# A change to a kernel

A Trainium2 kernel in raw Bass. Each change is traced through the code before it is run; then its result is given, and at the end why.

## The inputs

From the reference program:

~~~python
kernel_name = 'mk_adj_resnorm_d2_adj_256_1ca573'
~~~

The reference program's inputs, by name, type and shape:

~~~text
x: float32 [8, 2048, 256]
adj: float32 [8, 2048, 2048]
L0_gnn_weight: float32 [256, 256]
L0_gnn_bias: float32 [256]
L1_gnn_epsilon: float32 []
L1_gnn_W1: float32 [256, 1024]
L1_gnn_b1: float32 [1024]
L1_gnn_rms_weight: float32 [1024]
L1_gnn_W2: float32 [1024, 256]
L1_gnn_b2: float32 [256]
~~~

## The kernel

This version passes the check below. Parts that the changes do not touch are left out, as marked.

~~~python
from contextlib import ExitStack
import concourse.bass as bass
from concourse import mybir
F32 = mybir.dt.float32
F32R = mybir.dt.float32r
ALU = mybir.AluOpType
ACT = mybir.ActivationFunctionType
P = 128
QUADS = 4
QP = P // QUADS
LN_EPS = 1e-5
DEG_EPS = 1e-5
RMS_EPS = 1e-6
FILL = 2
def build(nc, x, adj, w0, bias0, eps, w1, b1, rms_w, w2, b2, y):
    B, N, D = x.shape
    H = w1.shape[1]
    NT = N // P
    CH = 512
    NJ = N // CH
    TPC = CH // P
    DK = D // P
    HK = H // P
    QW = N // QUADS
    UT = 2
    UPC = NT // UT
    UNITS = 2 * NJ * UPC
    RING = 3
    assert D == 256 and QW == CH and UPC == 8 and TPC == QUADS and DK == 2
# ... lines 30 to 34 left out
    agg_scratch = nc.dram_tensor("agg_scratch", [B * NJ, P, DK * CH], F32)
    x1_scratch = nc.dram_tensor("x1_scratch", [B * NJ, P, TPC * D], F32)
    with ExitStack() as both:
        def keep(name, shape, dt=F32):
            return both.enter_context(nc.sbuf_tensor(name, shape, dt))
        def keep_sem(name):
            return both.enter_context(nc.semaphore(name))
# ... lines 42 to 46 left out
        w1s = in_at("w1s", [P, 2, DK, H], 0, F32R)
        w2s = in_at("w2s", [P, HK, 2, D], 2, F32R)
        agg_raw = in_at("agg_raw", [P, 2, DK, CH], 4)
        agg_in = in_at("agg_in", [P, 2, 2, DK, CH], 14, F32R)
        x1_offset = nc.sbuf_base
        x1 = keep("x1", [P, 2 * TPC, D])
# ... lines 53 to 55 left out
        agg = keep("agg", [P, 2, DK, CH], F32R)
        agg_rows = nc.alloc_sbuf_tensor_at("agg_rows", [P, QUADS, CH], F32, offset=agg_offset)
# ... lines 58 to 62 left out
        psum = [both.enter_context(nc.psum_tensor(f"bank{i}", [P, CH], F32)) for i in range(8)]
        shared = locals()
        aggregate(nc, shared)
        dense(nc, shared)
POOL_UNITS = ((1, 3, 5, 7), (1, 3), (3,), (2, 5), (3, 7), (2, 6), (2, 6), (1, 3, 6))
DVE_SUMS = (13,)
PART_TILES = 8
LATE_TILES = 2
FOLD_AT = (7, 2)
DEG_AT = (7, 5)
PART_AT = {(5, 2): [0], (5, 4): [1], (5, 6): [2], (6, 0): [3], (6, 2): [4], (6, 4): [5], (6, 6): [6], (7, 0): [7]}
NODE_LOAD_AT = {(1, 4): [8], (1, 7): [9], (2, 3): [10], (2, 6): [11], (3, 2): [12], (3, 5): [13], (4, 1): [14], (4, 4): [15]}
NODE_SUM_AT = {(1, 7): [8], (2, 3): [9], (2, 6): [10], (3, 2): [11], (3, 5): [12], (4, 1): [13], (4, 4): [14], (4, 7): [15]}
T_AT = {(5, 2): [0], (5, 4): [1], (5, 6): [2], (6, 0): [3], (6, 2): [4], (6, 4): [5], (6, 6): [6], (7, 0): [7],
        (7, 2): [8], (7, 5): [9], (8, 0): [10], (8, 2): [11], (8, 4): [12], (8, 7): [13]}
LATE_T_AT = {(1, 1): [14], (1, 4): [15]}
# ... lines 79 to 88 stand in the diff
X1_FEAT_AT = {(3, 3): [0], (3, 4): [1], (3, 5): [2], (3, 6): [3], (4, 2): [4], (4, 3): [5], (4, 6): [6], (4, 7): [7]}
def aggregate(nc, g):
    B, N, D, NT, CH, NJ, TPC, DK, UT, UPC, UNITS, RING = (
        g[k] for k in ("B", "N", "D", "NT", "CH", "NJ", "TPC", "DK", "UT", "UPC", "UNITS", "RING"))
    adj_rows, adj_nodes, x_rows, x_pairs, agg_scratch, x1_scratch = (
        g[k] for k in ("adj_rows", "adj_nodes", "x_rows", "x_pairs", "agg_scratch", "x1_scratch"))
    ident, psum, at, w1s, w2s, x1, x1_rows, sum_rows, agg_raw, agg, agg_rows = (
        g[k] for k in ("ident", "psum", "at", "w1s", "w2s", "x1", "x1_rows", "sum_rows", "agg_raw", "agg", "agg_rows"))
    b1_sb, rms_sb, agg_stored, agg_here, w_ready = (
        g[k] for k in ("b1_sb", "rms_sb", "agg_stored", "agg_here", "w_ready"))
    last_batch = B - 1
    CPB = 2 * NJ
    LU = NJ * UPC
    XS = 4
    X1S = 2 * TPC
    PAIRS = NT // UT
    with ExitStack() as ctx:
        def sb(name, shape, dt=F32):
            return ctx.enter_context(nc.sbuf_tensor(name, shape, dt))
        def sem(name):
            return ctx.enter_context(nc.semaphore(name))
        feat_offset = nc.sbuf_base
        feat = sb("feat", [P, NT, 2, D], F32R)
        unit_hi = sb("unit_hi", [P, RING, UT * CH], F32R)
        unit_lo = sb("unit_lo", [P, RING, UT * CH], F32R)
        w0s = sb("w0s", [P, DK, 2, D], F32R)
        fold = sb("fold", [P, P])
        bias = sb("bias", [P, D])
        eps_sb = sb("eps_sb", [P, 1])
        third = sb("third", [P, QUADS, CH])
        x_in = third[:, 0:2, :].rearrange("p q (s d) -> p (q s) d", d=D)
        part = sb("part", [P, NT, QUADS])
        sums = sb("sums", [P, NT])
        deg = sb("deg", [P, NT])
        dinv = sb("dinv", [P, NT])
        minus_half = sb("minus_half", [P, NT])
        wait_here = sb("wait_here", [P, 1])
        ln_eps = sb("ln_eps", [P, TPC])
        stats = sb("stats", [P, 6])
        mean_var = sb("mean_var", [P, TPC, 2])
        var_eps = sb("var_eps", [P, TPC])
        rstd = sb("rstd", [P, TPC])
        w0_in = sum_rows[:, 0:DK * D].rearrange("p (k d) -> p k d", d=D)
# ... lines 132 to 138 stand in the diff
                                             offset=feat_offset + i * QUADS * CH * 4)[:, :, :] for i in range(4)]
        feat_x = nc.alloc_sbuf_tensor_at("feat_x", [P, NT, 2, D], F32, offset=feat_offset)
        places = [third[:, :, :], x1_rows[:, :, :], agg_rows[:, :, :], *feat_rows,
                  sum_rows[:, :].rearrange("p (q f) -> p q f", q=QUADS)]
# ... lines 143 to 149 stand in the diff
        sum_rows_in = sem("sum_rows_in")
        x_loaded = [sem(f"x_loaded{s}") for s in range(XS)]
        x_pair_in = [sem(f"x_pair_in{p}") for p in range(PAIRS)]
        consts_in = sem("consts_in")
        pool_consts = sem("pool_consts")
        w0_hi = sem("w0_hi")
        w0_ready = sem("w0_ready")
        act_summed = sem("act_summed")
        dve_summed = sem("dve_summed")
        node_summed = sem("node_summed")
        transposed = sem("transposed")
        sums_folded = sem("sums_folded")
        deg_ready = sem("deg_ready")
        dinv_ready = sem("dinv_ready")
# ... lines 164 to 166 left out
        unit_free = sem("unit_free")
# ... lines 168 to 170 left out
        agg_lo = sem("agg_lo")
        w_in = sem("w_in")
        w_hi = sem("w_hi")
        y_ready = sem("y_ready")
        biased = sem("biased")
        summed = sem("summed")
        stats_done = sem("stats_done")
        var_ready = sem("var_ready")
        veps_ready = sem("veps_ready")
        rstd_ready = sem("rstd_ready")
        x1_ready = sem("x1_ready")
        x1_stored = [sem(f"x1_stored{h}") for h in range(2)]
        eps_added = sem("eps_added")
        block = ctx.enter_context(nc.Block())
        def over_batches(eng, body):
# ... lines 186 to 192 stand in the diff
            c, u = unit_of(b, slot_c, slot_u)
            j = c % NJ
            return at[:, UT * u:UT * u + UT, j * CH:(j + 1) * CH]
        def ring_view(ring, b, c, u):
            return ring[:, (b * UNITS + c * UPC + u) % RING, :].rearrange("p (t n) -> p t n", t=UT)
        def pool_splits(c, u):
            return u in POOL_UNITS[c]
        def pool_units(n):
            return sum(pool_splits(v // UPC, v % UPC) for v in range(n))
        POOL_TOTAL = pool_units(UNITS)
        def wait_lo(eng, b, n):
            p = pool_units(n)
            if n - p:
                eng.wait_ge(dve_lo, b * (UNITS - POOL_TOTAL) + n - p)
            if p:
                eng.wait_ge(pool_lo, b * POOL_TOTAL + p)
# ... lines 209 to 218 left out
            assert s == place_of(k, True) and k == max(n for n in range(NT) if FIRST_PLACES[n] == s)
            assert k == max(n for n in range(NT) if LATER_PLACES[n] == s)
            return rows_in[s], (FIRST_PLACES.count(s) + b * LATER_PLACES.count(s)) * 16 * QUADS
        def x_here(b, t):
            return x_loaded[t % XS], (b * (NT // XS) + t // XS + 1) * 16 * QUADS
        def rows_view(k, first):
            return places[place_of(k, first)]
        ACT_TILES = NT - len(DVE_SUMS)
        def first_sums(k):
            d = sum(n <= k for n in DVE_SUMS)
            if k in DVE_SUMS:
                return dve_summed, d
            return act_summed, k + 1 - d
# ... lines 232 to 239 stand in the diff
                return [u - 5]
            if c == 2 and u == 0:
                return [TPC - 1]
# ... lines 243 to 249 stand in the diff
                return [u - 4]
            if 2 <= c < NJ and 3 <= u < 7:
# ... lines 252 to 267 stand in the diff
                return [NJ - 1]
            return []
        @block.sync
        def _(sp):
            sp.dma_start(w0_in, g["w0"].rearrange("(k p) d -> p k d", p=P)).then_inc(consts_in, 16)
            sp.dma_start(bias[:, :], g["bias0"].to_broadcast([P, D])).then_inc(consts_in, 16)
            sp.dma_start(eps_sb[:, :], g["eps"].to_broadcast([P, 1])).then_inc(consts_in, 16)
            with nc.allow_non_contiguous_dma(reason="a hidden unit's bias and weight go to its partition"):
                sp.dma_start(b1_sb[:, :], g["b1"].rearrange("(h p) -> p h", p=P)).then_inc(consts_in, 16)
                sp.dma_start(rms_sb[:, :], g["rms_w"].rearrange("(h p) -> p h", p=P)).then_inc(consts_in, 16)
            def wait_all(*waits):
                for semaphore, value in waits:
                    sp.wait_ge(semaphore, value)
# ... lines 281 to 286 left out
            def load_first(k):
                before = max((n for n in range(k) if place_of(n, True) == place_of(k, True)), default=None)
                if place_of(k, True) == SUM_PLACE and before is None:
                    load_rows(0, k, True, (w0_ready, 1))
                elif before is None:
# ... lines 292 to 294 left out
            def load_later(b, k):
                s = place_of(k, False)
                before = max((n for n in range(k) if place_of(n, False) == s), default=None)
                if before is not None and before < PART_TILES:
                    load_rows(b + 1, k, False, (transposed, (b + 1) * NT + before + 1), later_sums(b + 1, before))
                elif before is not None:
# ... lines 301 to 322 left out
            def load_x(b, t):
                src = [x_rows[b, t, q] for q in range(QUADS)]
                if t < XS:
# ... lines 326 to 328 left out
                else:
                    wait_all((summed, b * NT + t - XS + 2))
                for q in range(QUADS):
                    sp.dma_start(x_in[QP * q:QP * (q + 1), t % XS, :], src[q]).then_inc(x_loaded[t % XS], 16)
# ... lines 333 to 345 left out
            def body(b, is_last):
                for c in range(1, CPB + 1):
                    for u in range(UPC):
                        if (c, u) == (1, 0):
                            for t in range(XS):
                                load_x(b, t)
                        for t in (NODE_LOAD_AT if b else FIRST_NODE_LOAD_AT).get((c, u), []) if not is_last else []:
                            load_nodes(b, t)
                        for t in scaled_at(b, c, u):
                            if t + XS < NT:
                                load_x(b, t + XS)
# ... lines 357 to 360 left out
                        for k in ROWS_AT.get((c, u), []):
                            load_later(b, k)
                        for p in X_PAIR_AT.get((c, u), []):
                            load_x_pair(b + 1, p, (unit_free, b * UNITS + (CPB - 1) * UPC + p + 1 + RING))
                if is_last:
                    load_for_dense()
            def load_for_dense():
# ... lines 368 to 373 left out
                wait_lo(sp, last_batch, LU + (NJ - 1) * UPC + 3)
# ... lines 375 to 383 left out
        def _(act):
# ... lines 385 to 396 left out
            def sum_part(b, k):
                act.wait_ge(*rows_here(b + 1, k, False))
                act.wait_ge(act_summed, ACT_TILES + b * PART_TILES + k)
                for q in range(QUADS):
                    last = act.activation(y_ps[q][:, :], rows_view(k, False)[:, q, :], ACT.Copy,
# ... lines 402 to 407 left out
            def split_x(b, t):
# ... lines 409 to 412 left out
                act.wait_ge(x_pair_in[t // UT], (b + 1) * 16 * QUADS)
                act.activation(feat[:, t, 0, :], feat_x[:, t, 1, :], ACT.Copy,
                               scale=dinv[:, t:t + 1]).then_inc(feat_hi, 1)
            def split_x1(b, t):
                act.wait_ge(unit_free, b * UNITS + LU - UPC + t // UT + 1 + RING)
                act.wait_ge(x1_ready, b * NT + t + 1)
                act.copy(feat[:, t, 0, :], x1[:, t % X1S, :]).then_inc(feat_hi, 1)
            def split_unit(b, c, u):
                chunk, part_of = unit_of(b, c, u)
                if chunk < NJ and part_of == 0:
                    act.wait_ge(transposed, b * NT + TPC * (chunk + 1))
                if c >= NJ and u == 0:
                    act.wait_ge(eps_added, b * NJ + c - NJ + 1)
# ... lines 426 to 432 stand in the diff
                        act.wait_ge(agg_stored[p], (b * (NJ // 2) + 1) * 16)
                elif c <= NJ:
                    act.wait_ge(y_ready, b * NT + TPC * c)
                elif c > NJ + 1:
# ... lines 437 to 445 stand in the diff
                act.dma_start(agg_scratch[b * NJ + (c - NJ)],
                              agg_rows[:, DK * (c % 2):DK * (c % 2 + 1), :].rearrange("p k n -> p (k n)"))\
                    .then_inc(agg_stored[c % 2], 16)
            for stored in agg_stored:
                act.sem_inc(stored, 16)
            act.wait_ge(consts_in, 5 * 16)
            act.copy(w0s[:, :, 0, :], w0_in).then_inc(w0_hi, 1)
            def sum_tiles(*tiles):
                for k in tiles:
                    sum_first(k)
            def split_group(g):
                for t in range(TPC * g, TPC * (g + 1)):
                    split_x(0, t)
            def slots(*numbers):
                for n in numbers:
                    split_unit(0, n // UPC, n % UPC)
            sum_tiles(0, 1, 2, 3)
            split_group(0)
            slots(0, 1)
            sum_tiles(4, 5, 6, 7)
            split_group(1)
            slots(2, 3)
            sum_tiles(8)
            slots(4)
            sum_tiles(9)
            slots(5)
            sum_tiles(10)
            slots(6)
            sum_tiles(11)
            slots(7)
# ... lines 476 to 486 stand in the diff
                        split_x(b, t)
                split_unit(b, c % CPB, u)
            def body(b, is_last):
                for c in range(1, CPB):
# ... lines 491 to 498 stand in the diff
                            for t in range(UT * p, UT * (p + 1)):
                                split_x1(b, t)
                        split_unit(b, c, u)
                        if not is_last:
                            for p in X_FEAT_AT.get((c, u), []):
                                for t in range(UT * p, UT * (p + 1)):
                                    split_x(b + 1, t)
                            for k in PART_AT.get((c, u), []):
                                sum_part(b, k)
                            for t in (NODE_SUM_AT if b else FIRST_NODE_SUM_AT).get((c, u), []):
                                sum_nodes(b, t)
                        elif c == CPB - 1 and u == 2:
                            act.wait_ge(w_in, 2 * 16)
                            wait_lo(act, b, LU + (NJ - 1) * UPC + 2)
                            act.copy(w1s[:, 0, :, :], w1_in).then_inc(w_hi, 1)
                            act.copy(w2s[:, :, 0, :], w2_in).then_inc(w_hi, 1)
                if is_last:
                    split_agg(b, CPB - 1)
                    store_agg(b, CPB - 1)
                    return
                for u in range(UPC):
                    if u == 2:
                        split_agg(b, CPB - 1)
                    if u == 3:
                        store_agg(b, CPB - 1)
                    unit(b + 1, CPB, u)
            over_batches(act, body)
        @block.gpsimd
        def _(pool):
# ... lines 528 to 540 left out
            def split_unit(b, c, u):
                pool.wait_ge(hi_ready, b * UNITS + c * UPC + u + 1)
                pool.tensor_tensor(ring_view(unit_lo, b, c, u), at_unit(b, c, u),
                                   ring_view(unit_hi, b, c, u).bitcast(F32), ALU.subtract).then_inc(pool_lo, 1)
            def invert(b):
                pool.wait_ge(deg_ready, b + NJ + 1)
                pool.tensor_tensor(dinv[:, :], deg[:, :], minus_half[:, :], ALU.pow).then_inc(dinv_ready, 1)
            def add_bias(b, t):
                pool.wait_ge(*x_here(b, t))
                pool.tensor_tensor(x_in[:, t % XS, :], x_in[:, t % XS, :], bias[:, :], ALU.add).then_inc(biased, 1)
            def find_rstd(b, j):
                pool.wait_ge(var_ready, b * NJ + j + 1)
                pool.tensor_tensor(var_eps[:, :], mean_var[:, :, 1], ln_eps[:, :], ALU.add).then_inc(veps_ready, 1)
                pool.wait_ge(veps_ready, b * NJ + j + 1)
                pool.tensor_tensor(rstd[:, :], var_eps[:, :], minus_half[:, 0:TPC], ALU.pow).then_inc(rstd_ready, 1)
            def invert_group(g):
                tiles = slice(TPC * g, TPC * (g + 1))
                pool.wait_ge(deg_ready, g + 1)
                pool.tensor_tensor(dinv[:, tiles], deg[:, tiles], minus_half[:, tiles], ALU.pow).then_inc(dinv_ready, 1)
            def slots(first, end):
                for n in range(first, end):
                    if pool_splits(n // UPC, n % UPC):
                        split_unit(0, n // UPC, n % UPC)
            invert_group(0)
            slots(0, 2)
# ... lines 566 to 573 stand in the diff
                        if (c, u) == DEG_AT and not is_last:
                            invert(b)
                        for j in normalised_at(b, c, u):
# ... lines 577 to 583 stand in the diff
                        split_unit(b + 1, 0, u)
            over_batches(pool, body)
        @block.vector
        def _(dve):
            dve.sem_inc(summed, 1)
            dve.sem_inc(agg_lo, 2)
            def transpose_rows(b, k, first):
                if k < NT - LATE_TILES:
                    dve.wait_ge(*rows_here(b, k, first))
                else:
                    dve.wait_ge(*late_rows_here(b, k))
                if b == 0 and k >= NT - LATE_TILES:
                    dve.wait_ge(act_summed, ACT_TILES)
                src = rows_view(k, first).rearrange("p q (t c) -> p q t c", c=QP)
# ... lines 598 to 605 left out
            def split_x(b, t):
                dve.wait_ge(feat_hi, b * 2 * NT + t + 1)
                dve.scalar_tensor_tensor(feat[:, t, 1, :], feat_x[:, t, 1, :], dinv[:, t:t + 1],
# ... lines 609 to 614 left out
            def split_unit(b, c, u):
                if pool_splits(c, u):
                    return
                dve.wait_ge(hi_ready, b * UNITS + c * UPC + u + 1)
                dve.tensor_tensor(ring_view(unit_lo, b, c, u), at_unit(b, c, u),
                                  ring_view(unit_hi, b, c, u).bitcast(F32), ALU.subtract).then_inc(dve_lo, 1)
            def find_group(g):
                dve.wait_ge(sums_folded, g + 1)
                tiles = slice(TPC * g, TPC * (g + 1))
                folded = fold_ps[:, TPC * g * QUADS:TPC * (g + 1) * QUADS].rearrange("p (t q) -> p t q", q=QUADS)
                for q in range(QUADS):
                    rows = slice(q * QP, (q + 1) * QP)
                    last = dve.tensor_scalar(deg[rows, tiles], folded[rows, :, q], DEG_EPS, None, op0=ALU.add)
                last.then_inc(deg_ready, 1)
            def find_deg(b, tiles):
                dve.wait_ge(sums_folded, b + NJ)
                folded = fold_ps[:, 0:tiles * QUADS].rearrange("p (t q) -> p t q", q=QUADS)
                for q in range(QUADS):
                    rows = slice(q * QP, (q + 1) * QP)
                    last = dve.tensor_scalar(deg[rows, 0:tiles], folded[rows, :, q], DEG_EPS, None, op0=ALU.add)
                if tiles < NT:
                    dve.wait_ge(node_summed, b * NODE_TILES)
                    last = dve.tensor_scalar(deg[:, tiles:NT], sums[:, tiles:NT], DEG_EPS, None, op0=ALU.add)
                last.then_inc(deg_ready, 1)
            def split_agg(b, c):
                if c >= NJ:
# ... lines 641 to 647 stand in the diff
            dve.tensor_tensor(w0s[:, :, 1, :], w0_in, w0s[:, :, 0, :].bitcast(F32), ALU.subtract)\
                .then_inc(w0_ready, 1)
            def transpose_tiles(*tiles):
                for k in tiles:
                    sum_first(k)
                    transpose_rows(0, k, True)
            def split_group(g):
                for t in range(TPC * g, TPC * (g + 1)):
                    split_x(0, t)
            def slots(*numbers):
                for n in numbers:
                    split_unit(0, n // UPC, n % UPC)
            transpose_tiles(0, 1, 2, 3)
            find_group(0)
            split_group(0)
            slots(0, 1)
            transpose_tiles(4, 5, 6, 7)
            find_group(1)
            split_group(1)
            slots(2, 3)
            transpose_tiles(8)
            slots(4)
            transpose_tiles(9)
            slots(5)
            transpose_tiles(10)
            slots(6)
            transpose_tiles(11)
            slots(7)
            find_group(2)
# ... lines 677 to 687 stand in the diff
                        split_x(b, t)
                split_unit(b, c % CPB, u)
            def body(b, is_last):
                def add_up(t):
                    if t == X1S or t == X1S + TPC:
                        h = (t - X1S) // TPC
                        dve.wait_ge(x1_stored[h], (b * (NJ // 2) + 1) * 16)
                    if t == 0:
                        dve.wait_ge(transposed, (b + 1) * NT)
                    if t >= X1S:
# ... lines 698 to 705 stand in the diff
                    dve.wait_ge(stats_done, b * NT + t + 1)
                    dve.memset(wait_here[:, :], 0.0)
                    last = dve.bn_aggr(mean_var[:, t % TPC, :], stats[:, :])
                    if t % TPC == TPC - 1:
                        last.then_inc(var_ready, 1)
                def normalise(j):
                    dve.wait_ge(rstd_ready, b * NJ + j + 1)
                    for i in range(TPC):
                        t = TPC * j + i
# ... lines 715 to 721 stand in the diff
                    first = TPC * j * step
                    diags = flat[:, first:first + tiles * step].rearrange("p (t w) -> p t w", w=step)[:, :, 0:P]
                    last = dve.scalar_tensor_tensor(diags, ident[:, :].unsqueeze(1).to_broadcast([P, tiles, P]),
                                                    eps_sb[:, 0:1], diags, op0=ALU.mult, op1=ALU.add)
                    if tiles < TPC:
                        t = TPC * j + tiles
                        diag = at[:, t, t * P:(t + 1) * P]
                        last = dve.scalar_tensor_tensor(diag, ident[:, :], eps_sb[:, 0:1], diag, op0=ALU.mult,
                                                        op1=ALU.add)
                    last.then_inc(eps_added, 1)
                def later_rows(k):
                    if k % TPC == 0:
                        wait_lo(dve, b, LU + UPC * (k // TPC + 1))
                    transpose_rows(b + 1, k, False)
                for c in range(1, CPB):
# ... lines 737 to 746 stand in the diff
                            normalise(i)
                        for p in X1_FEAT_AT.get((c, u), []):
                            for t in range(UT * p, UT * (p + 1)):
                                split_x1(b, t)
                        split_unit(b, c, u)
                        for k in (LATE_T_AT if b else FIRST_LATE_T_AT).get((c, u), []):
                            transpose_rows(b, k, False)
                        if not is_last:
                            if (c, u) == DEG_AT:
                                find_deg(b + 1, PART_TILES)
                            for p in X_FEAT_AT.get((c, u), []):
                                for t in range(UT * p, UT * (p + 1)):
                                    split_x(b + 1, t)
                            for k in T_AT.get((c, u), []):
                                later_rows(k)
                        elif c == CPB - 1 and u == 4:
# ... lines 763 to 768 left out
                if is_last:
                    split_agg(b, CPB - 1)
                    return
                for u in range(UPC):
                    if u == 2:
                        split_agg(b, CPB - 1)
                    unit(b + 1, CPB, u)
                    for k in T_AT.get((CPB, u), []):
# ... lines 777 to 779 left out
        def _(pe):
            pe.sem_inc(unit_free, RING)
# ... lines 782 to 784 left out
                pe.matmul(fold_ps[:, 0:tiles * QUADS], fold[:, :], part[:, 0:tiles, :].rearrange("p t q -> p (t q)"),
                          start=True, stop=True).then_inc(sums_folded, 1)
            def fold_group(g):
                pe.wait_ge(*first_sums(max(k for k in range(TPC * (g + 1)) if k not in DVE_SUMS)))
                if any(k < TPC * (g + 1) for k in DVE_SUMS):
                    pe.wait_ge(dve_summed, sum(k < TPC * (g + 1) for k in DVE_SUMS))
                tiles = slice(TPC * g, TPC * (g + 1))
                pe.matmul(fold_ps[:, TPC * g * QUADS:TPC * (g + 1) * QUADS], fold[:, :],
                          part[:, tiles, :].rearrange("p t q -> p (t q)"), start=True, stop=True)\
                    .then_inc(sums_folded, 1)
            def body(b, is_last):
                def times_w(j):
                    pe.wait_ge(agg_hi, b * NJ + j + 1)
# ... lines 798 to 833 stand in the diff
                                for part_of in range(2):
                                    pe.matmul(outs[ob], feat[:, t, part_of, ob * P:(ob + 1) * P], hi[:, tt, :],
                                              start=(t == 0 and part_of == 0), stop=False)
                        n = c * UPC + u + 1
                        if pool_splits(c, u):
                            pe.wait_ge(pool_lo, b * POOL_TOTAL + pool_units(n))
                        else:
                            pe.wait_ge(dve_lo, b * (UNITS - POOL_TOTAL) + n - pool_units(n))
                        for tt in range(UT):
                            t = UT * pair + tt
                            for ob in range(DK):
                                last = pe.matmul(outs[ob], feat[:, t, 0, ob * P:(ob + 1) * P], lo[:, tt, :],
                                                 start=False, stop=(t == NT - 1))
                        last.then_inc(unit_free, 1)
            over_batches(pe, body)
def dense(nc, g):
    B, D, H, CH, NJ, TPC, DK, HK = (g[k] for k in ("B", "D", "H", "CH", "NJ", "TPC", "DK", "HK"))
    agg_scratch, x1_scratch, y_rows = g["agg_scratch"], g["x1_scratch"], g["y_rows"]
    ident, psum, in_at, w1s, w2s, agg_in, agg_raw, b1_sb, rms_sb, agg_stored, agg_here, w_ready = (
        g[k] for k in ("ident", "psum", "in_at", "w1s", "w2s", "agg_in", "agg_raw", "b1_sb", "rms_sb", "agg_stored", "agg_here",
                       "w_ready"))
    NC = B * NJ
    with ExitStack() as ctx:
        def sb(name, shape, dt=F32):
            return ctx.enter_context(nc.sbuf_tensor(name, shape, dt))
        def sem(name):
            return ctx.enter_context(nc.semaphore(name))
        b2_sb = sb("b2_sb", [P, D])
# ... lines 862 to 865 left out
        x1_in = sb("x1_in", [P, 2, TPC, D])
# ... lines 867 to 873 left out
        out = sb("out", [P, 2, TPC, D])
# ... lines 875 to 878 left out
        h_ps = psum[0:2]
        o_ps = psum[2:6]
        sq_ps = psum[6]
        r_ps = psum[7]
# ... lines 883 to 933 left out
        def _(sp):
            sp.dma_start(b2_sb[:, :], g["b2"].to_broadcast([P, D])).then_inc(b2_in, 16)
# ... lines 936 to 961 left out
        def _(act):
            def split_agg(m, o):
                act.wait_ge(agg_here[o % 2], (used(m, o) + 1) * 16)
                wait(act, h_done, (NJ * m + o - 1) * HK)
                act.copy(agg_in[:, o % 2, 0, :, :], agg_raw[:, o % 2, :, :]).then_inc(ahi_ready, 1)
            def activate(m, o, h):
# ... lines 968 to 973 left out
                act.copy(s_hi[:, h, :], cur).then_inc(shi_ready, 1)
            split_agg(0, 0)
# ... lines 976 to 988 left out
            def step(m, o):
                i = NJ * m + o
                if there(m, o, 0):
                    for h in range(HK):
                        if h == 4 and there(m, o, -1):
                            split_agg(*((m, o + 1) if o + 1 < NJ else (m + 1, 0)))
# ... lines 995 to 1042 left out
        def _(dve):
# ... lines 1044 to 1058 left out
            def split_agg(m, o):
                dve.wait_ge(ahi_ready, NJ * m + o + 1)
                dve.tensor_tensor(agg_in[:, o % 2, 1, :, :], agg_raw[:, o % 2, :, :],
                                  agg_in[:, o % 2, 0, :, :].bitcast(F32), ALU.subtract).then_inc(agg_split, 1)
            split_agg(0, 0)
# ... lines 1064 to 1067 left out
            def add_up(m, o, t):
# ... lines 1069 to 1077 left out
                if i < NC - 2:
                    dve.tensor_tensor(v, bank[:, 0:D], x1_in[:, o % 2, t, :], ALU.add).then_inc(half_added, 1)
                    dve.wait_ge(half_added, n + 1)
                    dve.tensor_tensor(v, v, bank[:, D:2 * D], ALU.add).then_inc(o_read, 1)
                else:
# ... lines 1083 to 1086 left out
                    dve.tensor_tensor(v, bank[:, 0:D], x1_in[:, o % 2, t, :], ALU.add).then_inc(o_read, 1)
# ... lines 1088 to 1094 left out
            def step(m, o):
# ... lines 1096 to 1108 left out
                if there(m, o, -1):
                    split_agg(*((m, o + 1) if o + 1 < NJ else (m + 1, 0)))
# ... lines 1111 to 1129 left out
        def _(pe):
# ... lines 1131 to 1147 left out
            def step(m, o):
# ... lines 1149 to 1155 left out
                if there(m, o, 0):
                    for h in range(HK):
                        wait(pe, h_ready, i * HK + h - 1)
                        bank = h_ps[h % 2][:, :]
                        cols = slice(h * P, (h + 1) * P)
                        for k in range(DK):
                            pe.matmul(bank, w1s[:, 0, k, cols], a_hi[:, k, :], start=(k == 0), stop=False)
                            pe.matmul(bank, w1s[:, 0, k, cols], a_lo[:, k, :], start=False, stop=False)
                            last = pe.matmul(bank, w1s[:, 1, k, cols], a_hi[:, k, :], start=False, stop=(k == DK - 1))
# ... lines 1165 to 1169 left out
                if there(m, o, 2) and i < NC:
                    if i == 2:
                        pe.wait_ge(w_ready, 2)
                    for h in range(HK):
                        pe.wait_ge(slo_ready, (i - 2) * HK + h + 1)
                        for t in range(TPC):
                            if h == 0:
                                wait(pe, o_read, (i - 3) * TPC + t + 1)
                            cols = slice(t * P, (t + 1) * P)
                            pe.matmul(o_ps[t][:, :], s_hi[:, h, cols], w2s[:, h, :, :].rearrange("p s d -> p (s d)"),
                                      start=(h == 0), stop=False)
                            last = pe.matmul(o_ps[t][:, 0:D], s_lo[:, h, cols], w2s[:, h, 0, :],
# ... lines 1182 to 1185 left out
            def product(banks, h, t):
                cols = slice(t * P, (t + 1) * P)
                for s in range(2):
                    pe.matmul(banks[t][:, 0:D], s_hi[:, h, cols], w2s[:, h, s, :], start=(h == 0 and s == 0), stop=False)
                return pe.matmul(banks[t][:, 0:D], s_lo[:, h, cols], w2s[:, h, 0, :], start=False, stop=(h == HK - 1))
# ... lines 1191 to 1257 left out
~~~

## The check

Each version is built for the chip and then run in the instruction-level simulator with its race detector on. The run must end, and the outputs must be finite and agree with the reference within bounds. A version can fail by a data race, a semaphore race, a deadlock, NaN or inf, wrong values, a read of memory that it has not written, or a refusal by the build. The simulator fills memory that was never written with NaN and refuses most reads of bytes that still belong to an earlier tile. The race detector takes semaphore waits and drains, with what follows from them, as order. Queue order serves between TensorE's matmuls and transposes, except in the row-tile case below; on another engine it does not order a compute instruction's write after an earlier compute instruction's read, whatever the distance. It also counts as data races, when nothing orders them, two engines on one PSUM bank and 32-partition quadrant, reads included; two matmuls from different row tiles of one tiling mode into one bank and quadrant; and two Pool instructions in which different Q7 cores both read or both write the same 16 partitions, the cores being counted from each operand's start partition. A wait on an engine's compute instruction covers its earlier compute instructions. Most reads of SBUF or PSUM bytes last written under another tensor's name are refused, padding included.

## Change 1, to the kernel above

~~~diff
--- before.py
+++ after.py
@@ -79,10 +79,20 @@
 ROWS_AT = {(4, 5): [0], (5, 0): [1], (5, 1): [2], (5, 2): [3], (5, 4): [4], (5, 6): [5], (6, 0): [6], (6, 2): [7],
            (6, 4): [8], (6, 6): [9], (7, 0): [10], (7, 2): [11], (7, 4): [12], (8, 0): [13], (8, 2): [14], (8, 7): [15]}
 FIRST_ORDER = ((0, 0), (0, 1), (0, 2), (0, 3), (1, 0), (1, 1), (1, 2), (1, 3), (0, 4), (0, 5), (1, 4), (1, 5),
-               (0, 6), (0, 7), (1, 6), (1, 7))
-FIRST_NODE_LOAD_AT = {**NODE_LOAD_AT, (1, 7): [], (2, 1): [9], (2, 3): [], (2, 4): [10], (2, 6): [], (2, 7): [11]}
-FIRST_NODE_SUM_AT = {**NODE_SUM_AT, (1, 7): [], (2, 1): [8], (2, 3): [], (2, 4): [9], (2, 6): [], (2, 7): [10]}
-FIRST_LATE_T_AT = {(1, 5): [15], (1, 7): [14]}
+               (2, 0), (2, 1), (2, 2), (2, 3), (2, 4), (2, 5), (0, 6), (0, 7), (1, 6), (1, 7), (2, 6), (2, 7))
+FIRST_NODE_LOAD_AT = {(2, 3): [8], (2, 6): [9], (3, 1): [10], (3, 4): [11], (3, 6): [12], (4, 1): [13], (4, 4): [14],
+                      (4, 6): [15]}
+FIRST_NODE_SUM_AT = {(2, 6): [8], (3, 1): [9], (3, 4): [10], (3, 6): [11], (4, 1): [12], (4, 4): [13], (4, 6): [14],
+                     (5, 1): [15]}
+FIRST_LATE_T_AT = {(2, 3): [15], (2, 5): [14]}
+FIRST_BIAS_AT = {(2, 5): [0, 1], (2, 6): [2, 3], (3, 1): [4, 5], (3, 2): [6, 7], (3, 4): [8, 9], (3, 5): [10, 11]}
+FIRST_SCALE_AT = {(2, 7): [0, 1], (3, 0): [2, 3], (3, 2): [4, 5], (3, 3): [6, 7], (3, 5): [8, 9], (3, 6): [10, 11]}
+FIRST_NORM_AT = {(3, 1): [0], (3, 4): [1], (3, 7): [2]}
+FIRST_STORE_AT = {(3, 2): [0], (3, 5): [1], (4, 0): [2]}
+FIRST_AGG_AT = {(2, 6): 0, (3, 0): 1, (3, 2): 2}
+FIRST_W_AT = {(2, 6): 0, (3, 1): 1, (3, 4): 2}
+FIRST_EPS_AT = {(2, 6): [0], (3, 3): [1], (5, 2): [2], (5, 5): [3]}
+FIRST_DONE = (20, 22, 24)
 EPS_AT = {(2, 3): [0], (3, 3): [1], (5, 2): [2], (5, 5): [3]}
 X_PAIR_AT = {(7, 1): [0], (7, 2): [1], (7, 3): [2], (7, 4): [3], (7, 5): [4], (7, 6): [5], (7, 7): [6, 7]}
 X_FEAT_AT = {(8, u): [u] for u in range(8)}
@@ -132,7 +142,7 @@
         w1_in = x1[:, :, :].rearrange("p (k i) n -> p k (i n)", k=DK)
         w2_in = sum_rows[:, :].rearrange("p (h d) -> p h d", d=D)
         spare = at[:, 0:2 * QUADS, (NT - LATE_TILES) * P:N]
-        agg_ps = [[psum[2 * s + ob] for ob in range(DK)] for s in range(2)]
+        agg_banks = [[psum[2 * s + ob] for ob in range(DK)] for s in range(3)]
         y_ps = psum[4:8]
         fold_ps = psum[7]
         feat_rows = [nc.alloc_sbuf_tensor_at(f"feat_rows{i}", [P, QUADS, CH], F32,
@@ -143,7 +153,7 @@
         THIRD, X1_PLACE, AGG_PLACE, FEAT_PLACE, SUM_PLACE = 0, 1, 2, 3, 7
         FIRST_PLACES = [3, 4, 5, 6, THIRD, AGG_PLACE, X1_PLACE, SUM_PLACE,
                         5, 6, SUM_PLACE, X1_PLACE, THIRD, AGG_PLACE, X1_PLACE, SUM_PLACE]
-        EARLY = LU // NJ + UPC // 2
+        EARLY = 18
         LATER_PLACES = [THIRD, SUM_PLACE, X1_PLACE] * 5 + [SUM_PLACE]
         NODE_TILES = NT - PART_TILES
         rows_in = [sem(f"rows_in{s}") for s in range(len(places))]
@@ -186,7 +196,19 @@
             for b in range(B):
                 body(b, b == last_batch)
         def unit_of(b, c, u):
-            return FIRST_ORDER[c * UPC + u] if b == 0 and c < 2 else (c, u)
+            return FIRST_ORDER[c * UPC + u] if b == 0 and c < 3 else (c, u)
+        def agg_ps(b, c):
+            return agg_banks[2 if (b, c) == (0, 2) else c % 2]
+        def y_tile(b, j, i):
+            return psum[6 + i // 2][:, i % 2 * D:(i % 2 + 1) * D] if b == 0 and j < 3 else y_ps[i][:, 0:D]
+        def agg_at(b, c, u):
+            if b == 0 and c <= 3:
+                return FIRST_AGG_AT.get((c, u))
+            return c - 1 if u == 2 else None
+        def w_at(b, c, u):
+            if b == 0 and c <= 3:
+                return FIRST_W_AT.get((c, u))
+            return c - 1 if 1 <= c <= NJ and u == (1 if c == NJ else 2) else None
         def early(b, c, u):
             return b == 0 and c * UPC + u < EARLY
         def at_unit(b, slot_c, slot_u):
@@ -232,8 +254,8 @@
         def later_sums(b, k):
             return act_summed, ACT_TILES + (b - 1) * PART_TILES + k + 1
         def scaled_at(b, c, u):
-            if b == 0 and c in (1, 2) and (c, u) < (2, 4):
-                return {(2, 1): [0, 1], (2, 2): [2, 3]}.get((c, u), [])
+            if b == 0 and c <= 3:
+                return FIRST_SCALE_AT.get((c, u), [])
             if c == NJ:
                 return [TPC * (c - 1) + i for i in {3: [0, 1], 4: [2, 3]}.get(u, [])]
             if c == 1 and u >= 5:
@@ -243,7 +265,9 @@
             if 2 <= c < NJ and u >= 4:
                 return [TPC * (c - 1) + u - 4]
             return []
-        def biased_at(c, u):
+        def biased_at(b, c, u):
+            if b == 0 and c <= 3:
+                return FIRST_BIAS_AT.get((c, u), [])
             if c == NJ:
                 return [TPC * (c - 1) + i for i in {1: [0, 1], 2: [2, 3]}.get(u, [])]
             if c == 1 and u >= 4:
@@ -252,16 +276,18 @@
                 return [TPC * (c - 1) + u - 3]
             return []
         def normalised_at(b, c, u):
-            if b == 0 and c == 2:
-                return [0] if u == 3 else []
+            if b == 0 and (c, u) < (4, 1):
+                return FIRST_NORM_AT.get((c, u), [])
+            if (b, c, u) == (0, 4, 1):
+                return []
             if 2 <= c <= NJ and u == 1:
                 return [c - 2]
             if c == NJ and u == 6:
                 return [NJ - 1]
             return []
         def stored_at(b, c, u):
-            if b == 0 and c == 2:
-                return [0] if u == 4 else []
+            if b == 0 and (c, u) < (4, 3):
+                return FIRST_STORE_AT.get((c, u), [])
             if 2 <= c <= NJ and u == 2:
                 return [c - 2]
             if c == NJ and u == 7:
@@ -426,7 +452,7 @@
                 act.wait_ge(unit_free, b * UNITS + c * UPC + u + 1)
                 act.copy(ring_view(unit_hi, b, c, u), at_unit(b, c, u)).then_inc(hi_ready, 1)
             def split_agg(b, c):
-                act.wait_ge(unit_free, b * UNITS + (UPC * (c + 1) if b or c else 2 * UPC - 2) + RING)
+                act.wait_ge(unit_free, b * UNITS + (FIRST_DONE[c] if b == 0 and c < 3 else UPC * (c + 1)) + RING)
                 if c == 0:
                     act.wait_ge(transposed, NT - LATE_TILES)
                     for p in range(2):
@@ -437,9 +463,9 @@
                     act.wait_ge(agg_stored[c % 2], (b * (NJ // 2) + (c - NJ) // 2 + 1) * 16)
                 for ob in range(DK):
                     if c < NJ:
-                        last = act.copy(agg[:, 0, ob, :], agg_ps[c % 2][ob][:, :])
+                        last = act.copy(agg[:, 0, ob, :], agg_ps(b, c)[ob][:, :])
                     else:
-                        last = act.copy(agg_rows[:, DK * (c % 2) + ob, :], agg_ps[c % 2][ob][:, :])
+                        last = act.copy(agg_rows[:, DK * (c % 2) + ob, :], agg_ps(b, c)[ob][:, :])
                 last.then_inc(agg_hi if c < NJ else agg_lo, 1)
             def store_agg(b, c):
                 act.wait_ge(agg_lo, b * CPB + c + 3)
@@ -476,11 +502,13 @@
             split_group(2)
             slots(8, 9)
             sum_tiles(12)
-            slots(10)
+            slots(10, 11)
             sum_tiles(14)
-            slots(11)
+            slots(12, 13)
             sum_tiles(15)
+            slots(14, 15)
             split_group(3)
+            slots(16, 17)
             def unit(b, c, u):
                 for p in X_FEAT_AT.get((c, u), []) if c == CPB else []:
                     for t in range(UT * p, UT * (p + 1)):
@@ -491,8 +519,8 @@
                     for u in range(UPC):
                         if early(b, c, u):
                             continue
-                        if u == (2 if b or c > 1 else 6):
-                            split_agg(b, c - 1)
+                        if agg_at(b, c, u) is not None:
+                            split_agg(b, agg_at(b, c, u))
                         if c > NJ and u == 3:
                             store_agg(b, c - 1)
                         for p in X1_FEAT_AT.get((c, u), []):
@@ -566,8 +594,9 @@
             invert_group(1)
             slots(2, 8)
             invert_group(2)
-            slots(8, 12)
+            slots(8, 15)
             invert_group(3)
+            slots(15, 18)
             def body(b, is_last):
                 for c in range(1, CPB):
                     for u in range(UPC):
@@ -577,7 +606,7 @@
                             find_rstd(b, j)
                         if pool_splits(c, u) and not early(b, c, u):
                             split_unit(b, c, u)
-                        for t in biased_at(c, u):
+                        for t in biased_at(b, c, u):
                             add_bias(b, t)
                 if not is_last:
                     for u in POOL_UNITS[0]:
@@ -641,7 +670,7 @@
                     return
                 dve.wait_ge(agg_hi, b * NJ + c + 1)
                 for ob in range(DK):
-                    last = dve.tensor_tensor(agg[:, 1, ob, :], agg_ps[c % 2][ob][:, :],
+                    last = dve.tensor_tensor(agg[:, 1, ob, :], agg_ps(b, c)[ob][:, :],
                                              agg[:, 0, ob, :].bitcast(F32), ALU.subtract)
                 last.then_inc(agg_lo, 1)
             dve.wait_ge(w0_hi, 1)
@@ -677,11 +706,13 @@
             split_group(2)
             slots(8, 9)
             transpose_tiles(12)
-            slots(10)
+            slots(10, 11)
             transpose_tiles(13)
-            slots(11)
+            slots(12, 13, 14)
             find_group(3)
+            slots(15)
             split_group(3)
+            slots(16, 17)
             def unit(b, c, u):
                 for p in X_FEAT_AT.get((c, u), []):
                     for t in range(UT * p, UT * (p + 1)):
@@ -698,8 +729,8 @@
                         dve.wait_ge(feat_lo, b * 2 * NT + NT + t - X1S + 1)
                     x1_t = x1[:, t % X1S, :]
                     dve.wait_ge(biased, b * NT + t + 1)
-                    dve.wait_ge(y_ready, b * NT + t + 1)
-                    dve.scalar_tensor_tensor(x1_t, y_ps[t % TPC][:, 0:D], dinv[:, t:t + 1], x_in[:, t % XS, :],
+                    dve.wait_ge(y_ready, t // 2 * 2 + 2 if b == 0 and t < 3 * TPC else b * NT + t + 1)
+                    dve.scalar_tensor_tensor(x1_t, y_tile(b, t // TPC, t % TPC), dinv[:, t:t + 1], x_in[:, t % XS, :],
                                              op0=ALU.mult, op1=ALU.add).then_inc(summed, 1)
                     dve.wait_ge(summed, b * NT + t + 2)
                     dve.bn_stats(stats[:, :], x1_t).then_inc(stats_done, 1)
@@ -715,7 +746,7 @@
                         dve.tensor_scalar(x1[:, t % X1S, :], x1[:, t % X1S, :], mean_var[:, i, 0:1], rstd[:, i:i + 1],
                                           op0=ALU.subtract, op1=ALU.mult).then_inc(x1_ready, 1)
                 def add_eps(j):
-                    wait_lo(dve, b, UPC * (j + 1) if b or j else 2 * UPC)
+                    wait_lo(dve, b, FIRST_DONE[j] if b == 0 and j < 3 else UPC * (j + 1))
                     step = N + P
                     flat = at[:, :, :].rearrange("p t n -> p (t n)")
                     tiles = TPC if j + 1 < NJ else TPC - 1
@@ -737,10 +768,10 @@
                     for u in range(UPC):
                         if early(b, c, u):
                             continue
-                        for j in EPS_AT.get((c, u), []):
+                        for j in (EPS_AT if b else FIRST_EPS_AT).get((c, u), []):
                             add_eps(j)
-                        if u == (2 if b or c > 1 else 6):
-                            split_agg(b, c - 1)
+                        if agg_at(b, c, u) is not None:
+                            split_agg(b, agg_at(b, c, u))
                         for t in scaled_at(b, c, u):
                             add_up(t)
                         for i in normalised_at(b, c, u):
@@ -798,36 +829,44 @@
                     if j == 0:
                         pe.wait_ge(deg_ready, NJ)
                     pe.wait_ge(summed, b * NT + TPC * j + 1)
+                    if b == 0 and j < 3:
+                        pe.wait_ge(agg_lo, b * CPB + j + 3)
                     for i in range(TPC):
                         cols = slice(i * P, (i + 1) * P)
                         for k in range(DK):
                             for s in range(2):
-                                pe.matmul(y_ps[i][:, 0:D], agg[:, 0, k, cols], w0s[:, k, s, :],
+                                pe.matmul(y_tile(b, j, i), agg[:, 0, k, cols], w0s[:, k, s, :],
                                           start=(k == 0 and s == 0), stop=False)
+                        if b == 0 and j < 3:
+                            add_low(j, i)
+                    if b == 0 and j < 3:
+                        return
                     pe.wait_ge(agg_lo, b * CPB + j + 3)
                     for i in range(TPC):
-                        cols = slice(i * P, (i + 1) * P)
-                        for k in range(DK):
-                            last = pe.matmul(y_ps[i][:, 0:D], agg[:, 1, k, cols], w0s[:, k, 0, :],
-                                             start=False, stop=(k == DK - 1))
-                        last.then_inc(y_ready, 1)
+                        add_low(j, i)
+                def add_low(j, i):
+                    cols = slice(i * P, (i + 1) * P)
+                    for k in range(DK):
+                        last = pe.matmul(y_tile(b, j, i), agg[:, 1, k, cols], w0s[:, k, 0, :],
+                                         start=False, stop=(k == DK - 1))
+                    last.then_inc(y_ready, 1)
                 for c in range(CPB):
                     for u in range(UPC):
-                        if b == 0 and (c, u) in ((0, 0), (0, 2), (1, 0), (1, 4)):
-                            fold_group(((0, 0), (0, 2), (1, 0), (1, 4)).index((c, u)))
-                        if u == (7 if b == 0 and c == 1 else 1 if c == NJ else 2) and 1 <= c <= NJ:
-                            times_w(c - 1)
+                        if b == 0 and (c, u) in ((0, 0), (0, 2), (1, 0), (1, 7)):
+                            fold_group(((0, 0), (0, 2), (1, 0), (1, 7)).index((c, u)))
+                        if w_at(b, c, u) is not None:
+                            times_w(w_at(b, c, u))
                         if (c, u) == FOLD_AT and not is_last:
                             pe.wait_ge(*later_sums(b + 1, PART_TILES - 1))
                             fold_sums(PART_TILES)
                         chunk, pair = unit_of(b, c, u)
-                        if pair == 0:
+                        if pair == 0 and (b, chunk) != (0, 2):
                             pe.wait_ge(agg_lo, b * CPB + chunk + 1)
                         pe.wait_ge(hi_ready, b * UNITS + c * UPC + u + 1)
                         if chunk % NJ == 0:
                             pe.wait_ge(feat_lo, b * 2 * NT + chunk // NJ * NT + UT * (pair + 1))
                         hi, lo = ring_view(unit_hi, b, c, u), ring_view(unit_lo, b, c, u)
-                        outs = [agg_ps[chunk % 2][ob][:, :] for ob in range(DK)]
+                        outs = [agg_ps(b, chunk)[ob][:, :] for ob in range(DK)]
                         for tt in range(UT):
                             t = UT * pair + tt
                             for ob in range(DK):
~~~

### Trace

1. Hunks in order.
- Tables: `FIRST_ORDER` grows from 16 to 24 slots. First-batch tables for nodes, bias, scale, norm, store, agg, w and eps; `FIRST_DONE = (20, 22, 24)`.
- `agg_banks` gains a third pair, psum[4] and psum[5].
- `EARLY` becomes 18.
- `unit_of`, `agg_ps(b, c)`, `y_tile`, `agg_at`, `w_at` added or changed; y of the first batch's chunks 0-2 goes to halves of psum[6], psum[7].
- `scaled_at`, `biased_at`, `normalised_at`, `stored_at`: first-batch tables.
- Act `split_agg`: threshold and banks. Act, Pool and DVE preambles run to slot 17.
- DVE `add_up`, `add_eps`: new waits and operand.
- PE: `times_w` split with `add_low`, fold position (1,7), `agg_lo` wait skipped for (0, chunk 2).

2. Slot map. Slots 0-3 are chunk 0 pairs 0-3; 4-7 chunk 1; 8,9 are (0,4),(0,5); 10,11 are (1,4),(1,5); 12-17 chunk 2 pairs 0-5; 18,19 finish chunk 0; 20,21 chunk 1; 22,23 chunk 2. So 20, 22 and 24 units finish chunks 0, 1, 2, as `FIRST_DONE` says. All 24 pairs appear once, each chunk in pair order, so `start` at t=0 and `stop` at t=15 hold.

3. Does chunk 2 read feat too early? The `feat_lo` wait is only for `chunk % NJ == 0`. Chunk 2 pairs 0-5 (slots 12-17) follow chunk 0's pairs 0-5 (last at slot 9) on PE, and pairs 6,7 at 22,23 follow 18,19. Those PE waits already cover the tiles.

4. Who else touches banks 4 and 5 from slot 12 on? Act's `sum_tiles(15)` now follows `slots(12, 13)`, and `sum_part` dumps its output in `y_ps[q]`. `sum_first` is in left-out lines. The printed evidence points away from PSUM: `spare` is eight 256-column runs of `at`, 2048 words, exactly one row tile, in the columns of tiles 14 and 15. DVE holds those columns with `if b == 0 and k >= NT - LATE_TILES: dve.wait_ge(act_summed, ACT_TILES)`. That wait has a purpose only if Act's first sums dump there. This is an inference from an unseen line, and the residual risk.

5. Preamble cycle check around group 3. PE runs `fold_group(3)` before slot 15, needing Act's sum 15 and DVE's sum 13. Act has sum 15 after slot 13; slot 13 asks `unit_free` 14, hence PE slot 10 done. PE slot 14 needs the low half of slot 14 (c=1, u=6, not in (1, 3), so DVE): `slots(12, 13, 14)` stands before `find_group(3)`. Pool `slots(8, 15)` does 9 and 11, then inverts on `deg_ready` 4. Act's slot 15 (needs PE slot 12) precedes its `split_group(3)`. Slots 16,17 need PE 13,14. `slots(15, 18)` on Pool is empty; slot 19 is done in the body. No cycle.

6. Fold bank 7: can PE's group 3 matmul meet DVE's read for group 2? DVE's sum of tile 13 comes after `find_group(2)`, and PE waits `dve_summed`; a wait covers earlier instructions. `times_w(0)` then waits `deg_ready` NJ, covering the last fold read before bank 7 takes y.

7. Shared y banks. Tiles i=0,1 share bank 6, i=2,3 bank 7. The Trainium skill, on PSUM, states that a first matmul clears the written bits of the whole bank over the quadrants, not the data. Under the old split, tile 1's start would have spoilt tile 0's later low products. Here `add_low(j, i)` closes tile i before tile i+1 starts, and `agg_lo` is waited for beforehand. Tile 0's data stays.
DVE against PE on one bank: `t // 2 * 2 + 2` gives 2,2,4,4,6..., so both tiles of the bank are finished before either is read. Next trip: `times_w(1)` waits `summed` 5, that is the initial 1 plus tiles 0-3; `times_w(2)` waits 9; `times_w(3)` waits 13.

8. `times_w(3)` returns to banks 4-7. Banks 4,5 were read by split_agg(2) on Act and DVE at (3,2). DVE's add_up(11) at (3,6) comes later, and `summed` 13 covers it; DVE had waited `agg_hi`. Ordered.

9. Reuse of agg banks. After chunk m's split, `agg_lo` is m+3. Chunk 3 waits 4, so chunk 1 is out of banks 2,3; chunk 4 waits 5, so 0-2 are out. Skipping the wait for chunk 2 is sound: its banks are its own. The single `agg` buffer: split_agg(1) waits `y_ready` 4, split_agg(2) 8, split_agg(3) 12, each after PE's last use. split_agg(0) waits `transposed` 14, protecting row tile 13 at the same place.

10. Body schedule, first trips. Act (2,6) split_agg(0) needs `unit_free` 23: PE slots 0-19. PE (2,6) does `times_w(0)` before slot 22; DVE (2,6) produced `agg_lo` 3. DVE (2,7) add_up(0) needs `transposed` 16; late tiles are at (2,3) and (2,5). Pool's bias at (2,5) uses x loaded at sync (1,0). Bias 4,5 at (3,1) follow sync (2,7) loads, which wait `summed` for tiles 0,1.
Middle: split_agg(1) at (3,0); PE `times_w(1)` at (3,1) needs add_up(3) at (3,0), which needs `y_ready` 4 from PE slot 22. `times_w(2)` at (3,4) needs add_up(7) at (3,3). No backward edge.
Last: (4,1) `times_w(3)` waits the split at (4,2), which needs only slots through 31.

11. Normalisation: is `mean_var` overwritten while read? Norm 0 at (3,1), tile 4 at (3,2); between them DVE waits on its own `summed`, covering the normalise reads. `find_rstd(1)` waits `var_ready` 2, after normalise(0). Groups 0,1,2 occur at (3,1), (3,4), (3,7), the duplicate at (4,1) is blanked, group 3 stays at (4,6). x1 reuse: add_up(8) at (3,5) waits store 0 (sync (3,2)) and `feat_lo` 17 (pair 0 at (3,3)); tiles 10,11 need pair 1 at (3,4).

12. `add_eps(0)` at (2,6) waits low splits of 20 slots (7 Pool, 13 DVE); each lows' source hi is finished too, so chunk 0's columns are free. j=1 at (3,3) waits 22, j=2 waits 24. Counts agree.

13. Node loads: k+1 is loaded in the slot where k is summed, ending at (5,1). The waits in `load_nodes` and in the first-use branch of `load_later` are left out. If sync stalls at (5,0) until Act's sum at (5,1), Act there depends on PE slot 38 and on the load issued at (4,6), not on later sync work.

14. Weighing. No printed line gives a race, a cycle or a wrong value. The riskiest new access is two y tiles in one bank, closed by `add_low(j, i)` inside the loop and the rounded `y_ready` wait; next is Act's unseen first-sum output against banks 4,5, which by the `act_summed` guard likely goes to `spare` instead. The forecast is a pass.

Verdict before the run: it passes the check (chance of passing: 80 in 100).

### Result

The version passed the check. It also gave the right result on a Trainium2 chip.

## Why change 1 passed

A near version failed with a data race:

~~~text
PsumBankConflict: PSUM bank conflict (core 0): DVE READ(bank6) and the earlier PE WRITE(bank6) both use PSUM bank 6, partitions 0-31, and nothing orders them: the earlier instruction is PE instruction #280 and engine DVE is only synchronized with PE instructions through #274.
Prior Instruction I-8946 :  PE Matmult out=[dt.float32@bank6_set+256:[[512, 128], [1, 256]]] in=[dt.float32r@w0s_set+512:[[1024, 128], [1, 256]], dt.float32r@agg_set+1664:[[2048, 128], [1, 128]]] start_tensor_calc=False stop_tensor_calc=True tile_size=(128, 128) tile_position=(0, 0)  update:S[y_ready]++1
[cut]
~~~

From that version to this one:

~~~diff
--- before.py
+++ after.py
@@ -730,5 +730,5 @@
                     x1_t = x1[:, t % X1S, :]
                     dve.wait_ge(biased, b * NT + t + 1)
-                    dve.wait_ge(y_ready, b * NT + t + 1)
+                    dve.wait_ge(y_ready, t // 2 * 2 + 2 if b == 0 and t < 3 * TPC else b * NT + t + 1)
                     dve.scalar_tensor_tensor(x1_t, y_tile(b, t // TPC, t % TPC), dinv[:, t:t + 1], x_in[:, t % XS, :],
                                              op0=ALU.mult, op1=ALU.add).then_inc(summed, 1)
~~~

Batch 0's first three chunks put two y tiles in one PSUM bank: `y_tile` gives tiles i = 0, 1 the halves of `psum[6]` and i = 2, 3 those of `psum[7]`. The easiest break is DVE reading an even tile while PE still fills the odd one. `dve.wait_ge(y_ready, t // 2 * 2 + 2 if b == 0 and t < 3 * TPC else b * NT + t + 1)` prevents it: t = 0 and 1 both wait for 2, t = 2 and 3 for 4, t = 10 and 11 for 12.

The near version waited for t + 1. Its message names a PE write at `bank6_set+256`, the second half, with agg offset 1664 = 1024 + 512 + 128: low part, k = 1, i = 1. That is an odd tile's last `add_low` matmul. DVE was synchronized through #274 and the write is #280; a tile takes 4 + 2 = 6 matmuls, exactly one tile. The reader is likely `add_up` of the even tile; the cut message does not name it.

The rule, from the stated check and the Trainium skill's page on PSUM, is that two engines on one bank and 32-partition quadrant must be ordered even at disjoint columns. Before the change each tile had its own bank of `y_ps`, so t + 1 sufficed. PE's return to a bank is held by `pe.wait_ge(summed, b * NT + TPC * j + 1)`.

The trace in hindsight. The forecast was right. Step 7 decided it: it named the rounded wait with 2, 2, 4, 4, and `add_low` closing each tile before the next starts. The recount agrees elsewhere: 20 slots hold 7 Pool and 13 DVE splits, `split_agg(0)` waits for 23, `times_w(1)` for `summed` 5, chunk 3 for `agg_lo` 4. 

Step 4 rested on left-out lines, inferring from `act_summed` that Act's first sums go to `spare`. The pass shows no conflict on banks 4 and 5, but not where those sums go. Step 13 left the waits of `load_nodes` and `load_later` unread; the simulator run ended, so they do not deadlock there.

To carry over. When a change packs two matmul outputs into one PSUM bank and 32-partition quadrant, check that each reader on another engine waits for the last write to the bank, or that the later write is ordered after the read, and that one tile's accumulation closes before the other's starting matmul.
